# A change to a kernel

A Trainium2 kernel in raw Bass. Each change is traced through the code before it is run; then its result is given, and at the end why.

## The inputs

From the reference program:

~~~python
kernel_name = 'mk_decoder_postln_d1_seqx_r4_ef0be5'
~~~

The reference program's inputs, by name, type and shape:

~~~text
x: float32 [4, 512, 256]
ctx_768: float32 [4, 64, 192]
L0_attn_Wq: float32 [256, 256]
L0_attn_bq: float32 [256]
L0_attn_Wk: float32 [256, 256]
L0_attn_bk: float32 [256]
L0_attn_Wv: float32 [256, 256]
L0_attn_bv: float32 [256]
L0_attn_Wo: float32 [256, 256]
L0_attn_bo: float32 [256]
L0_xattn_w_q: float32 [256, 1024]
L0_xattn_w_k: float32 [192, 1024]
L0_xattn_w_v: float32 [192, 1024]
L0_xattn_w_out: float32 [1024, 256]
L0_xattn_b_out: float32 [256]
L0_ffn_Wg: float32 [8, 256]
L0_ffn_W1: float32 [8, 256, 1024]
L0_ffn_b1: float32 [8, 1024]
L0_ffn_W2: float32 [8, 1024, 256]
L0_ffn_b2: float32 [8, 256]
~~~

## The kernel

This version passes the check below. Parts that the changes do not touch are left out, as marked.

~~~python
import concourse.bass as bass
from concourse import mybir
from contextlib import ExitStack
F32 = mybir.dt.float32
F16 = mybir.dt.float16
I32 = mybir.dt.int32
U32 = mybir.dt.uint32
ALU = mybir.AluOpType
ACT = mybir.ActivationFunctionType
AX = mybir.AxisListType
NB, S, D = 4, 512, 256
T = NB * S
NQ = S // 128
NT = T // 128
DC = D // 128
H, HD = 16, 16
PAIRS = H // 2
GROUPS = H // 4
XH, XD, KV, DCOND = 16, 64, 64, 192
XA = XH * XD
# ... lines 21 to 24 left out
HALVES = SLOTS // 128
EPS = 1e-5
WS = 64.0
XS = 16.0
QS = 4.0
NEG = -60000.0
STACK = 3 * HD
ROWS = 64
def max_items():
    items = []
    for t in range(NQ):
        pairs = max(1, 512 // (128 * (t + 1)))
        if PAIRS % pairs:
            pairs = 1
        items += [(t, par, p, pairs) for par in range(2) for p in range(0, PAIRS, pairs)]
# ... lines 40 to 45 left out
def prepare_steps():
    second = project_steps(1)
    steps = project_steps(0) + [("cT", 0), ("cT", 1), ("W", 0), ("W", 1)] + second[0:2]
    work = [(kind, n, k) for kind, n in [("kv", n) for n in range(4)] for k in range(4)]
    work += [(kind, n, None) for kind, n in second[2:]]
    work += [(kind, n, k) for n in range(2 * NB) for kind in ("A", "VW") for k in range(4)]
    first, last, m = 6, 6 + 16 + 6 + 30, 0
    for at, (kind, n, k) in enumerate(work):
# ... lines 54 to 60 left out
def alpha_steps():
    steps, n = [("s", 0), ("s", 1)], 0
    for u in range(UNITS):
        gr, j = u // NQ, u % NQ
        upto = len(MAXES) * (gr * 10 + (3, 5, 6, 10)[j]) // (10 * GROUPS)
        half = (n + upto + 1) // 2
        if u + 1 < UNITS:
            steps.append(("s", 2 * u + 2))
        steps += [("m", k) for k in range(n, half)]
        if u + 1 < UNITS:
            steps.append(("s", 2 * u + 3))
        if u + 1 < UNITS:
            steps += [("m", k) for k in range(half, upto)]
# ... lines 74 to 76 left out
        if u + 1 == UNITS:
            steps += [("m", k) for k in range(half, upto)]
# ... lines 79 to 88 left out
LOOP = NB - 2
def trip_steps(i):
    skipped = () if not isinstance(i, int) else PROJECT if i < NB - 1 else PROJECT + MAXIMA
    return [step for step in ALPHA + BETA if step[0] not in skipped]
def later(i, n):
    return not isinstance(i, int) or i + n < NB
def run_trips(eng, trip):
    with eng.Fori(0, LOOP) as i:
        trip(i)
    for i in range(LOOP, NB):
        trip(i)
G_KINDS = ("xT", "q", "v", "cT", "m", "mT", "ct", "cx", "o", "xa", "O")
R_KINDS = ("W", "kv", "A", "VW", "s", "S", "T")
P_KINDS = ("Tp",)
class Slots:
    def __init__(self, steps, kinds, banks, full, empty, start):
        self.steps, self.kinds = steps, kinds
        self.banks, self.full, self.empty, self.start = banks, full, empty, start
    def uses(self, i):
        return [step for step in self.steps(i) if step[0] in self.kinds]
    def at(self, i, kind, n):
        use, k = self.uses(i).index((kind, n)), len(self.banks)
        if isinstance(i, int):
            use += sum(len(self.uses(None if j < LOOP else j)) for j in range(i))
            return use % k, use // k + self.start
        assert len(self.uses(i)) % k == 0
        return use % k, i * (len(self.uses(i)) // k) + use // k + self.start
def flat(ap):
    return ap.rearrange("p a b -> p (a b)")
# ... lines 118 to 120 left out
class Projection:
    def __init__(self, nc, k, g, hi_count, s):
        self.nc, self.k, self.g, self.hi_count, self.s = nc, k, g, hi_count, s
    def pe_x(self, pe, i, n, loaded):
        slot, value = self.g.at(i, "xT", n)
        pe.wait_ge(self.s["x_in"], loaded)
        positive(pe, self.g.empty[slot], value)
# ... lines 128 to 132 left out
    def pe_q(self, pe, i, n):
        if n % 4 == 0:
            for c in range(2):
                slot, value = self.g.at(i, "xT", n // 4 * 2 + c)
                pe.wait_ge(self.g.empty[slot], value + 1)
        slot, value = self.g.at(i, "q", n)
        pe.wait_ge(self.g.empty[slot], value)
        w, m, w_hl, xT = n % 4 // 2, n % 2, self.k["w_hl"], self.k["xT"]
        three(self.nc, self.g.banks[slot][:, :], lambda hl, c: w_hl[:, hl, w, c, m * 128:m * 128 + 128],
              lambda hl, c: xT[:, hl, c, :], DC).then_inc(self.g.full[slot], 1)
    def pe_v(self, pe, i, n):
        slot, value = self.g.at(i, "v", n)
        pe.wait_ge(self.g.empty[slot], value)
        w_hl, xT = self.k["w_hl"], self.k["xT"]
        for t in range(2):
            at = (2 * (n % 2) + t) * 128
            last = three(self.nc, self.g.banks[slot][:, t * D:t * D + D], lambda hl, c: xT[:, hl, c, at:at + 128],
                         lambda hl, c: w_hl[:, hl, 2, c, :], DC)
        last.then_inc(self.g.full[slot], 1)
    def act_x(self, act, i, n):
        slot, value = self.g.at(i, "xT", n)
        act.wait_ge(self.g.full[slot], value + 1)
        self.nc.scalar.activation(self.k["xT"][:, 0, n % 2, :], self.g.banks[slot][:, :], ACT.Copy,
                                  scale=XS).then_inc(self.s["hi_done"], 1)
    def act_q(self, act, i, n, before):
        qf = self.k["qf"]
        slot, value = self.g.at(i, "q", n)
        act.wait_ge(self.g.full[slot], value + 1)
        positive(act, self.s["qlo_done"], before + max(n - 1, 0))
        self.nc.scalar.activation(qf[:, n % 2, :], self.g.banks[slot][:, :], ACT.Identity,
                                  bias=self.k["qk_bias"][:, n % 4 // 2, n % 2:n % 2 + 1],
                                  scale=QS / (WS * XS) * (HD ** -0.5 if n % 4 < 2 else 1.0)
                                  ).then_inc(self.g.empty[slot], 1)
    def dve_x(self, dve, i, n):
        slot, _ = self.g.at(i, "xT", n)
        xT = self.k["xT"]
        dve.wait_ge(self.s["hi_done"], self.hi_count(i, "xT", n))
        self.nc.vector.scalar_tensor_tensor(xT[:, 1, n % 2, :], self.g.banks[slot][:, :], XS, xT[:, 0, n % 2, :],
                                            ALU.mult, ALU.subtract).then_inc(self.g.empty[slot], 1)
    def dve_v(self, dve, i, n, copied):
        slot, value = self.g.at(i, "v", n)
        dve.wait_ge(self.g.full[slot], value + 1)
        positive(dve, self.s["v_copied"], copied)
        self.nc.vector.scalar_tensor_tensor(
            self.k["v_next"][:, 2 * (n % 2):2 * (n % 2) + 2, :], self.g.banks[slot][:, :]
            .rearrange("p (t d) -> p t d", t=2), 1.0 / (WS * XS),
            self.k["b_rows"][:, 1:2, :].to_broadcast([128, 2, D]), ALU.mult, ALU.add).then_inc(self.g.empty[slot], 1)
    def dve_q(self, dve, i, n, stored):
        slot, value = self.g.at(i, "q", n)
        if n % 4 == 0:
            positive(dve, self.s["qk_stored"], stored)
        dve.wait_ge(self.g.empty[slot], value + 1)
        self.nc.vector.tensor_copy(self.k["qk"][:, 0, n % 4, :], self.k["qf"][:, n % 2, :]
                                   ).then_inc(self.s["qhi_done"], 1)
    def pool_q(self, pool, n, before):
        qf, qk = self.k["qf"], self.k["qk"]
        pool.wait_ge(self.s["qhi_done"], before + n + 1)
        self.nc.gpsimd.tensor_tensor(qk[:, 1, n % 4, :], qf[:, n % 2, :], qk[:, 0, n % 4, :],
                                     ALU.subtract).then_inc(self.s["qlo_done"], 1)
# ... lines 192 to 194 left out
    def sp_store(self, sp, b):
        for hl in range(2):
            sp.dma_start(self.k["dram"]["qk"][bass.ds(b * 4 * D + hl * 2 * D, 2 * D), :]
                         .rearrange("(m p) s -> p m s", p=128), self.k["qk"][:, hl, :, :]
                         ).then_inc(self.s["qk_stored"], 16)
    def sp_stack(self, sp, b, qs, ks, done):
        rows = self.k["dram"]["qk"][bass.ds(b * 4 * D, 4 * D), :].rearrange(
            "(l t p r d) s -> l t r d p s", l=2, t=2, r=2, d=HD)
        for t, (dst, parts) in enumerate(((qs, (0, 0, 1)), (ks, (0, 1, 0)))):
            for par in range(2):
                for n, hl in enumerate(parts):
                    row = 64 * par + n * HD
                    sp.dma_start(dst[row:row + HD, :, :], rows[hl, t, par, :, :, :]).then_inc(done, 16)
def three(nc, out, left, right, n):
    for k in range(n):
        for m, (a, b) in enumerate(((0, 0), (0, 1), (1, 0))):
            last = nc.tensor.matmul(out, left(a, k), right(b, k), start=(k == 0 and m == 0),
                                    stop=(k == n - 1 and m == 2))
    return last
def score_maxima(nc, k, bank, item, qs, ks):
    t, par, p0, pairs = item
    rows, wide = slice(64 * par, 64 * par + ROWS), 128 * (t + 1)
    for n in range(pairs):
        nc.tensor.matmul(bank[:, n * wide:n * wide + wide], qs[rows, p0 + n, t * 128:t * 128 + 128],
                         ks[rows, p0 + n, 0:wide], start=True, stop=False)
        last = nc.tensor.matmul(bank[:, (n + 1) * wide - 128:(n + 1) * wide], k["ident16"][:, :], k["causal"][:, :],
                                start=False, stop=True)
    return last
def reduce_maxima(nc, k, bank, item):
    t, par, p0, pairs = item
    wide = 128 * (t + 1)
    return nc.vector.tensor_reduce(k["rowmax"][:, t, par * PAIRS + p0:par * PAIRS + p0 + pairs],
                                   bank[:, 0:pairs * wide].rearrange("p (n w) -> p n w", n=pairs), AX.X, ALU.max)
def prepare_block(nc, ctx, dram, keep):
    def sb(name, shape, dt=F32):
        return ctx.enter_context(nc.sbuf_tensor(name, shape, dt))
    def sem(name):
        return ctx.enter_context(nc.semaphore(name))
    ident, ident16, causal = keep["ident"], keep["ident16"], keep["causal"]
    w_hl, qk_bias, b_rows, power = keep["w_hl"], keep["qk_bias"], keep["b_rows"], keep["power"]
    w_f = sb("w_f", [128, 4, DC, D])
# ... lines 236 to 248 stand in the diff
    r = Slots(lambda _: PREPARE, R_KINDS, R, [sem(f"pr_full{i}") for i in range(2)], [sem(f"pr_empty{i}") for i in range(2)], 0)
    g = Slots(lambda _: PREPARE, G_KINDS, G, [sem(f"pg_full{i}") for i in range(4)], [sem(f"pg_empty{i}") for i in range(4)], 0)
    HIS = [step for step in PREPARE if step[0] in ("xT", "W", "kv", "A", "VW")]
    def hi_count(i, kind, n):
        return HIS.index((kind, n)) + 1
    s = {name: sem("p_" + name) for name in ("x_in", "hi_done", "qlo_done", "qhi_done", "qk_stored", "v_copied")}
    hi_done = s["hi_done"]
    w_in = [sem(f"w_in{i}") for i in range(2)]
    wkv_in = [sem(f"wkv_in{i}") for i in range(2)]
# ... lines 258 to 271 stand in the diff
        def tokens(b, dst, done):
            sp.dma_start(dst[:, :, :], dram["x"][b * S:b * S + S, :]
                         .rearrange("(t p) d -> p t d", p=128)).then_inc(done, 16)
        def store(pieces):
            for kind, m in pieces:
                n = PIECES.index((kind, m))
                slot, value = r.at(0, kind, m)
                sp.wait_ge(r.empty[slot], value + 1)
                if kind == "A":
                    c, q = m // 4, m % 4
                    dst = dram["ax"].rearrange("(b p) (l c n) -> p l b c n", p=128, l=2, c=DC)[
# ... lines 283 to 292 stand in the diff
        for n, w in enumerate(("Wq", "Wk", "Wv", "Wo")):
            sp.dma_start(w_f[:, n, :, :], dram[w].rearrange("(c p) n -> p c n", p=128)).then_inc(w_in[n // 2], 16)
            if n == 1:
                sp.dma_start(qk_bias[:, 0, :], dram["bq"]).then_inc(b_in, 16)
                sp.dma_start(qk_bias[:, 1, :], dram["bk"]).then_inc(b_in, 16)
        sp.dma_start(cond[:, :, :], dram["cond"].rearrange("(t p) d -> p t d", p=128)).then_inc(c_in, 16)
# ... lines 299 to 305 stand in the diff
        tokens(0, keep["x_res"], xr_in)
        slot, value = g.at(0, "xT", 1)
        sp.wait_ge(g.full[slot], value + 1)
        tokens(1, keep["x_tok"], s["x_in"])
        sp.wait_ge(s["qlo_done"], 4)
        project.sp_store(sp, 0)
        sp.wait_ge(s["qk_stored"], 32)
        sp.wait_ge(stack_set, 4)
        project.sp_stack(sp, 0, keep["qs_e"], keep["ks_e"], stack_in)
        slot, value = g.at(0, "xT", 3)
        sp.wait_ge(g.full[slot], value + 1)
# ... lines 317 to 321 left out
        before = PREPARE.index(("mT", 1))
        store([step for step in PIECES if PREPARE.index(step) < before])
        for n in range(2):
            slot, value = g.at(0, "mT", n)
            sp.wait_ge(g.empty[slot], value + 1)
        sp.dma_start(dram["m"], keep["neg_maxT"][:, :]).then_inc(m_stored, 16)
        sp.wait_ge(m_stored, 16)
        for par in range(2):
            row = 64 * par + STACK
            sp.dma_start(keep["qs_e"][row:row + 1, :, :], dram["m"][par * PAIRS:(par + 1) * PAIRS, :]
# ... lines 332 to 337 left out
        sp.wait_ge(s["x_in"], 48)
        sp.wait_ge(xr_in, 16)
    @block.gpsimd
    def _(pool):
        P = nc.gpsimd
        P.memset(ident[:, :], 0.0).then_inc(const_step, 1)
        P.memset(causal[:, :], 0.0).then_inc(const_step, 1)
        pool.wait_ge(const_step, 2)
        P.affine_select(out=ident[:, :], in_=ident[:, :], compare_op=ALU.not_equal, fill=1.0, base=0,
                        pattern=[[-1, 128]], channel_multiplier=1).then_inc(const_step, 1)
        P.affine_select(out=causal[:, :], in_=causal[:, :], compare_op=ALU.is_ge, fill=NEG, base=0,
# ... lines 349 to 354 stand in the diff
        P.memset(power[:, 0:NQ], EPS).then_inc(const_step, 1)
        P.memset(power[:, NQ:], -0.5).then_inc(const_step, 1)
# ... lines 357 to 362 stand in the diff
            slot, value = g.at(0, "v", n)
            pool.wait_ge(g.empty[slot], value + 1)
        project.pool_v()
        for n in range(4, 8):
            project.pool_q(pool, n, 0)
    @block.scalar
    def _(act):
        A = nc.scalar
        def hi(out, bank, kind, n, scale):
            slot, value = r.at(0, kind, n)
            act.wait_ge(r.full[slot], value + 1)
            A.activation(out, bank(R[slot]), ACT.Copy, scale=scale).then_inc(hi_done, 1)
        for kind, n in PREPARE:
            if kind == "xT":
                project.act_x(act, 0, n)
                if n == 1:
                    for w in range(2):
                        act.wait_ge(w_in[w], 2 * 16)
                        A.activation(w_hl[:, 0, 2 * w:2 * w + 2, :, :].rearrange("p w c n -> p (w c n)"),
                                     w_f[:, 2 * w:2 * w + 2, :, :].rearrange("p w c n -> p (w c n)"), ACT.Copy,
                                     scale=WS).then_inc(w_hi, 1)
                    act.wait_ge(bias_done, 2)
            elif kind == "q":
                project.act_q(act, 0, n, 0)
            elif kind == "cT":
                slot, value = g.at(0, kind, n)
                act.wait_ge(g.full[slot], value + 1)
                rows = 128 if n == 0 else DCOND - 128
                A.activation(cT[0:rows, n, :], G[slot][0:rows, 0:NB * KV], ACT.Copy).then_inc(g.empty[slot], 1)
# ... lines 392 to 399 stand in the diff
                                 scale=WS).then_inc(wout_hi, 1)
            elif kind in ("A", "VW"):
                use = PIECES.index((kind, n))
                if use >= 4:
                    act.wait_ge(staged[use % 4], use // 4 * 32)
                slot, value = r.at(0, kind, n)
                act.wait_ge(r.full[slot], value + 1)
                if kind == "A":
                    for par in range(2):
                        last = A.activation(piece(use, 0, par), R[slot][:, par, :]
                                            .rearrange("p (x b k) -> p x b k", x=2, b=NB), ACT.Copy, scale=1.0 / XS)
                else:
                    last = A.activation(stage[:, use % 4, 0, :], flat(R[slot][:, :, :]), ACT.Copy, scale=1.0 / XS)
                last.then_inc(hi_done, 1)
            elif kind == "mT":
                slot, value = g.at(0, kind, n)
                act.wait_ge(g.full[slot], value + 1)
                A.activation(keep["neg_maxT"][:, n * 256:n * 256 + 256], G[slot][0:H, 0:256], ACT.Copy, scale=-1.0
                             ).then_inc(g.empty[slot], 1)
    @block.vector
    def _(dve):
        V = nc.vector
        dve.wait_ge(b_in, 2 * 16)
        V.tensor_scalar(qk_bias[:, 0, :], qk_bias[:, 0, :], QS * HD ** -0.5, None, ALU.mult).then_inc(bias_done, 1)
        V.tensor_scalar(qk_bias[:, 1, :], qk_bias[:, 1, :], QS, None, ALU.mult).then_inc(bias_done, 1)
        def lo(out, bank, high, kind, n, scale):
            slot, _ = r.at(0, kind, n)
            dve.wait_ge(hi_done, hi_count(0, kind, n))
            V.scalar_tensor_tensor(out, bank(R[slot]), scale, high, ALU.mult, ALU.subtract).then_inc(r.empty[slot], 1)
        for kind, n in PREPARE:
            if kind == "xT":
                project.dve_x(dve, 0, n)
                if n == 1:
                    for w in range(2):
                        part = slice(2 * w, 2 * w + 2)
                        dve.wait_ge(w_hi, w + 1)
                        V.scalar_tensor_tensor(w_hl[:, 1, part, :, :].rearrange("p w c n -> p (w c n)"),
                                               w_f[:, part, :, :].rearrange("p w c n -> p (w c n)"), WS,
                                               w_hl[:, 0, part, :, :].rearrange("p w c n -> p (w c n)"),
                                               ALU.mult, ALU.subtract).then_inc(w_lo, 1)
            elif kind == "q":
                project.dve_q(dve, 0, n, n // 4 * 32)
            elif kind == "v":
                if n == 0:
                    dve.wait_ge(r_in, 3 * 16)
                project.dve_v(dve, 0, n, n // 2)
            elif kind == "W":
# ... lines 447 to 454 stand in the diff
                                           wout[:, 0, :, :].rearrange("p k n -> p (k n)"),
                                           ALU.mult, ALU.subtract).then_inc(wout_lo, 1)
            elif kind == "A":
                use = PIECES.index((kind, n))
                slot, _ = r.at(0, kind, n)
                dve.wait_ge(hi_done, hi_count(0, kind, n))
                for par in range(2):
                    for x in range(2):
                        last = V.scalar_tensor_tensor(piece(use, 1, par)[:, x, :, :],
                                                      R[slot][:, par, x * NB * KV:(x + 1) * NB * KV]
                                                      .rearrange("p (b k) -> p b k", b=NB), 1.0 / XS,
                                                      piece(use, 0, par)[:, x, :, :], ALU.mult, ALU.subtract)
                last.then_inc(r.empty[slot], 1)
            elif kind == "VW":
                use = PIECES.index((kind, n))
                lo(stage[:, use % 4, 1, :], lambda b: flat(b[:, :, :]), stage[:, use % 4, 0, :], kind, n, 1.0 / XS)
            elif kind == "m":
                slot, value = g.at(0, kind, n)
                dve.wait_ge(g.full[slot], value + 1)
                reduce_maxima(nc, keep, G[slot], MAXES[n]).then_inc(g.empty[slot], 1)
    @block.tensor
    def _(pe):
        M = nc.tensor
        def opened(slots, kind, n):
            slot, value = slots.at(0, kind, n)
            positive(pe, slots.empty[slot], value)
            return slots.banks[slot], slots.full[slot]
        def read(slots, kind, n):
            slot, value = slots.at(0, kind, n)
            pe.wait_ge(slots.empty[slot], value + 1)
        pe.wait_ge(consts, 1)
        for kind, n in PREPARE:
# ... lines 487 to 496 left out
            elif kind == "cT":
                pe.wait_ge(c_in, 16)
                bank, full = opened(g, kind, n)
                rows = 128 if n == 0 else DCOND - 128
                for t in range(KT):
                    last = M.transpose(bank[0:rows, t * 128:t * 128 + 128], cond[:, t, n * 128:n * 128 + rows],
                                       ident[:, :])
                last.then_inc(full, 1)
            elif kind == "W":
                pe.wait_ge(wq_in, 16)
                bank, full = opened(r, kind, n)
                for k in range(4):
                    for c in range(DC):
                        at = k * D + c * 128
                        last = M.transpose(flat(bank[:, :, :])[:, at:at + 128],
                                           wq_f[:, c, (4 * n + k) * 128:(4 * n + k) * 128 + 128], ident[:, :])
                last.then_inc(full, 1)
            elif kind in ("kv", "kv+"):
                n, k = (n, 3) if kind == "kv" else (n // 4, n % 4)
                if k == 0:
                    pe.wait_ge(wkv_in[n // 2], 2 * 16)
# ... lines 518 to 544 stand in the diff
                n, k = (n, 3) if kind == "VW" else (n // 4, n % 4)
                if n == 0 and k == 0:
                    for m in range(2, 4):
                        read(r, "kv", m)
# ... lines 549 to 561 stand in the diff
                if n == 0:
                    pe.wait_ge(stack_in, 12 * 16)
                bank, full = opened(g, kind, n)
                score_maxima(nc, keep, bank, MAXES[n], keep["qs_e"], keep["ks_e"]).then_inc(full, 1)
            elif kind == "mT":
                if n == 0:
                    for m in range(len(MAXES) - 4, len(MAXES)):
                        read(g, "m", m)
                bank, full = opened(g, kind, n)
                for t in range(2):
                    last = M.transpose(bank[0:H, t * 128:t * 128 + 128], keep["rowmax"][:, 2 * n + t, :], ident[:, :])
                last.then_inc(full, 1)
def attention_block(nc, ctx, dram, keep):
    START = 1
    def sb(name, shape, dt=F32):
        return ctx.enter_context(nc.sbuf_tensor(name, shape, dt))
    def sem(name):
        return ctx.enter_context(nc.semaphore(name))
# ... lines 580 to 586 left out
    ctxT = sb("ctxT", [128, 2, DC, S], F16)
    x1 = sb("x1", [128, NQ, D])
    x1_b = sb("x1_b", [128, NQ, D])
    x1T = sb("x1T", [128, 2, DC, S], F16)
# ... lines 591 to 594 left out
    e_x = sb("e_x", [128, NQ, XA])
# ... lines 596 to 598 left out
    pT = sb("pT", [128, 2, 2, PAIRS, 128], F16)
    a_x = sb("a_x", [128, 2, DC, XA], F16)
    vw = sb("vw", [128, 2, PAIRS, D], F16)
    R = [ctx.enter_context(nc.psum_tensor(f"R{i}", [128, 2, 512], F32)) for i in range(2)]
    PV = ctx.enter_context(nc.psum_tensor("PV", [128, 2, 512], F32))
    G = [ctx.enter_context(nc.psum_tensor(f"G{i}", [128, 512], F32)) for i in range(2)]
    r = Slots(trip_steps, R_KINDS, R, [sem(f"r_full{i}") for i in range(2)], [sem(f"r_empty{i}") for i in range(2)],
# ... lines 606 to 613 left out
    def hi_count(i, kind, n):
        if not isinstance(i, int):
            return i * len(HIS) + HIS.index((kind, n)) + 1
        here = [step for step in HIS if step[0] not in PROJECT]
        return LOOP * len(HIS) + (i - LOOP) * len(here) + here.index((kind, n)) + 1
    s = {name: sem(name) for name in ("x_in", "hi_done", "qlo_done", "qhi_done", "qk_stored", "v_copied")}
    hi_done, x_in, v_copied, qk_stored, qlo_done = (s["hi_done"], s["x_in"], s["v_copied"], s["qk_stored"],
# ... lines 621 to 628 left out
    project = Projection(nc, keep, g, hi_count, s)
# ... lines 630 to 632 left out
    def _(sp):
        for free in (g.full[0], g.full[1], g.empty[0], g.empty[1], r.full[0], r.full[1], r.empty[0], r.empty[1],
                     pt.full[0], pt.empty[0],
# ... lines 636 to 641 left out
        def load_vw(b):
            sp.dma_start(vw[:, :, :, :].rearrange("p l k n -> p (l k n)"),
                         dram["vw"][bass.ds(b * 128, 128), :]).then_inc(vw_in, 16)
        load_ax(0)
        load_vw(0)
        def trip(i):
# ... lines 648 to 650 left out
            sp.wait_ge(g.empty[slot], value + 1)
# ... lines 652 to 655 left out
            for par in range(2):
                row = 64 * par + STACK
                sp.dma_start(qs_e[row:row + 1, :, :], dram["m"][par * PAIRS:(par + 1) * PAIRS, :]
                             .unsqueeze(0)).then_inc(stack_e, 16)
            if later(i, 2):
                slot, value = g.at(i, "xT", 1)
                sp.wait_ge(g.full[slot], value + 1)
                sp.dma_start(keep["x_tok"][:, :, :], dram["x"][bass.ds((i + 3) % NB * S, S), :]
                             .rearrange("(t p) d -> p t d", p=128)).then_inc(x_in, 16)
            slot, value = g.at(i, "o", 1)
            sp.wait_ge(g.empty[slot], value + 1)
# ... lines 667 to 680 left out
        for done, count in ((x_in, LOOP * 16 + START), (xr_in, (NB - 1) * 16 + START),
                            (stack_m, LOOP * 12 * 16 + START), (stack_e, (NB - 1) * 14 * 16 + START),
                            (ax_in, NB * 16), (vw_in, NB * 16)):
            sp.wait_ge(done, count)
    @block.gpsimd
    def _(pool):
        P = nc.gpsimd
        def root(i, n):
            pool.wait_ge(var_done, i * 4 + n + 1)
            P.tensor_tensor(rstd[:, 2 * n:2 * n + 2], meanvar[:, 2 * n:2 * n + 2, 1], power[:, 0:2],
                            ALU.add).then_inc(pool_step, 1)
            pool.wait_ge(pool_step, i * 4 + n + 1)
            P.tensor_tensor(rstd[:, 2 * n:2 * n + 2], rstd[:, 2 * n:2 * n + 2], power[:, NQ:NQ + 2],
                            ALU.pow).then_inc(rstd_done, 1)
        def trip(i):
            for n in range(SCORES):
                slot, value = r.at(i, "s", n)
                pool.wait_ge(r.empty[slot], value + 1)
                pool.sem_inc(exp_seen, 1)
                diag = probs[:, n % 4, :, 0:128]
                P.affine_select(out=diag, in_=diag, compare_op=ALU.is_ge, fill=0.0, base=0,
                                pattern=[[0, 2], [1, 128]], channel_multiplier=-1).then_inc(probs_ready, 1)
                if n == SCORES // 2:
                    pool.wait_ge(xr_in, i * 16 + START)
                    P.tensor_tensor(x_res[:, :, :], x_res[:, :, :],
# ... lines 706 to 716 left out
            P.tensor_tensor(x1_b[:, :, :], x1[:, :, :],
                            b_rows[:, 2:3, :].to_broadcast([128, NQ, D]), ALU.add).then_inc(x1b_done, 1)
            for t in range(NQ):
                pool.wait_ge(e_inv, i * NQ + t + 1)
                e3 = e_x[:, t, :].rearrange("p (h k) -> p h k", h=XH)
                P.tensor_tensor(e3, e3, xinv[:, t, :].unsqueeze(2).to_broadcast([128, XH, KV]),
                                ALU.mult).then_inc(e_prob, 1)
# ... lines 724 to 727 left out
    def _(act):
        A = nc.scalar
        def hi(i, kind, n, out, slots, bank, scale):
            slot, value = slots.at(i, kind, n)
            act.wait_ge(slots.full[slot], value + 1)
            A.activation(out, bank(slots.banks[slot]), ACT.Copy, scale=scale).then_inc(hi_done, 1)
        def trip(i):
            def pv_out(gr):
                act.wait_ge(probs_used, i * UNITS + NQ * (gr + 1) + START)
                A.activation(cu[:, gr % 2, :], PV[:, gr % 2, :], ACT.Copy).then_inc(pv_empty[gr % 2], 1)
            for n in range(SCORES):
# ... lines 739 to 743 left out
                A.activation(probs[:, n % 4, :, 0:S - 128 * j], R[slot][:, :, 0:S - 128 * j], ACT.Exp,
                             scale=1.0 / (QS * QS)).then_inc(r.empty[slot], 1)
                if j == 0 and n % 2 == 1 and gr > 0:
                    pv_out(gr - 1)
            hi(i, "cx", 0, ctxT[:, 0, 0, :], g, lambda b: b[:, :], XS)
            pv_out(GROUPS - 1)
            if later(i, 1):
                act.wait_ge(m_stored, i * 16 + START)
                for n in range(2):
                    slot, value = g.at(i, "mT", n)
                    act.wait_ge(g.full[slot], value + 1)
                    A.activation(keep["neg_maxT"][:, n * 256:n * 256 + 256], G[slot][0:H, 0:256], ACT.Copy,
                                 scale=-1.0).then_inc(g.empty[slot], 1)
            if later(i, 2):
                project.act_x(act, i, 0)
            hi(i, "cx", 1, ctxT[:, 0, 1, :], g, lambda b: b[:, :], XS)
# ... lines 760 to 763 left out
            for c in range(DC):
                hi(i, "xa", c, x1T[:, 0, c, :], g, lambda b: b[:, :], XS)
            def x_exp(t):
                slot, value = r.at(i, "S", t)
                act.wait_ge(r.empty[slot], value + 1)
                A.activation(e_x[:, t, :], e_x[:, t, :], ACT.Exp,
                             scale=XD ** -0.5 / (WS * XS)).then_inc(e_exp, 1)
            def p_hi(t):
                slots, kind = turned(t)
                hi(i, kind, t, pT[:, t % 2, 0, :, :].rearrange("p k q -> p (k q)"), slots, lambda b: flat(b[:, :, :]), WS)
# ... lines 774 to 783 left out
    def _(dve):
        V = nc.vector
        STEPS_DVE = GROUPS + 4 + 2 * NQ
        def trip(i):
# ... lines 788 to 792 left out
            def lo(kind, n, out, slots, bank, high, scale):
                slot, _ = slots.at(i, kind, n)
                dve.wait_ge(hi_done, hi_count(i, kind, n))
                V.scalar_tensor_tensor(out, bank(slots.banks[slot]), scale, high, ALU.mult, ALU.subtract
                                       ).then_inc(slots.empty[slot], 1)
            def normalize(gr):
# ... lines 799 to 802 left out
                V.tensor_tensor(ctx_tok[:, :, gr * 64:gr * 64 + 64].rearrange("p t (h d) -> p t h d", h=4),
                                bank[:, :, :, 0:HD], inv[:, gr, :, :].unsqueeze(3).to_broadcast([128, NQ, 4, HD]),
                                ALU.mult).then_inc(g.empty[slot], 1)
# ... lines 806 to 814 left out
            def scaled(n, out, buf, done):
                dve.wait_ge(rstd_done, i * 4 + n + 1)
                for t in range(n % 2 * 2, n % 2 * 2 + 2):
                    at = n // 2 * NQ + t
                    dst = out[:, t:t + 1, :] if out is buf else out[:, bass.ds(i * NQ + t, 1), :]
                    last = V.tensor_scalar(dst, buf[:, t:t + 1, :], meanvar[:, at, 0:1], rstd[:, at:at + 1],
                                           ALU.subtract, ALU.mult)
                last.then_inc(done, 1)
            for kind, n in trip_steps(i):
                if kind == "m":
                    slot, value = g.at(i, kind, n)
                    dve.wait_ge(g.full[slot], value + 1)
                    reduce_maxima(nc, keep, G[slot], MAXES[n]).then_inc(g.empty[slot], 1)
                elif kind == "ct":
                    normalize(n)
                elif kind == "cx":
                    lo("cx", n, ctxT[:, 1, n, :], g, lambda b: b[:, :], ctxT[:, 0, n, :], XS)
# ... lines 832 to 834 left out
            for n in range(2):
                slot, value = g.at(i, "o", n)
                dve.wait_ge(g.full[slot], value + 1)
                V.scalar_tensor_tensor(x1[:, 2 * n:2 * n + 2, :],
                                       G[slot][:, :].rearrange("p (t d) -> p t d", t=2), 1.0 / (WS * XS),
                                       x_res[:, 2 * n:2 * n + 2, :], ALU.mult, ALU.add).then_inc(g.empty[slot], 1)
                dve.wait_ge(g.empty[slot], value + 1)
# ... lines 842 to 847 left out
            for c in range(DC):
                lo("xa", c, x1T[:, 1, c, :], g, lambda b: b[:, :], x1T[:, 0, c, :], XS)
            def x_shift(t):
                slot, value = r.at(i, "S", t)
                dve.wait_ge(r.full[slot], value + 1)
                s3 = flat(R[slot][:, :, :]).rearrange("p (h k) -> p h k", h=XH)
                after(V.tensor_reduce(xmax[:, t, :], s3, AX.X, ALU.max))
                V.tensor_tensor(e_x[:, t, :].rearrange("p (h k) -> p h k", h=XH), s3,
                                xmax[:, t, :].unsqueeze(2).to_broadcast([128, XH, KV]),
                                ALU.subtract).then_inc(r.empty[slot], 1)
# ... lines 858 to 862 left out
            def p_lo(t):
                high = pT[:, t % 2, 0, :, :].rearrange("p k q -> p (k q)")
                slots, kind = turned(t)
                lo(kind, t, pT[:, t % 2, 1, :, :].rearrange("p k q -> p (k q)"), slots, lambda b: flat(b[:, :, :]), high, WS)
            def x_out(t):
                slot, value = g.at(i, "O", t)
                dve.wait_ge(g.full[slot], value + 1)
                V.scalar_tensor_tensor(x2[:, t, :], G[slot][:, 0:D], 1.0 / (WS * WS), x1_b[:, t, :],
                                       ALU.mult, ALU.add).then_inc(g.empty[slot], 1)
                if t % 2 == 1:
                    dve.wait_ge(g.empty[slot], value + 1)
# ... lines 874 to 902 left out
    def _(pe):
        M = nc.tensor
        def trip(i):
            def opened(slots, kind, n):
                slot, value = slots.at(i, kind, n)
                pe.wait_ge(slots.empty[slot], value)
                return slots.banks[slot], slots.full[slot]
            def read(slots, kind, n):
                slot, value = slots.at(i, kind, n)
                pe.wait_ge(slots.empty[slot], value + 1)
            def transposed(kind, c, src):
                bank, full = opened(g, kind, c)
                for t in range(NQ):
                    last = M.transpose(bank[:, t * 128:t * 128 + 128], src[:, t, c * 128:c * 128 + 128], ident[:, :])
                last.then_inc(full, 1)
            def score(n):
# ... lines 919 to 921 left out
                for par in range(2):
                    rows = slice(64 * par, 64 * par + ROWS)
                    last = M.matmul(bank[:, par, 0:S - 128 * j], ks_e[rows, p, 128 * j:128 * j + 128],
# ... lines 925 to 946 left out
            for kind, n in trip_steps(i):
# ... lines 948 to 1005 left out
                elif kind == "O":
# ... lines 1007 to 1011 left out
                    three(nc, bank[:, 0:D], lambda hl, k: pT[:, n % 2, hl, k, :],
                          lambda hl, k: vw[:, hl, k, :], PAIRS).then_inc(full, 1)
        run_trips(nc.tensor, trip)
def expert_block(nc, ctx, dram, keep):
    ident, ident16, z = keep["ident"], keep["ident16"], keep["x2_all"]
    def sb(name, shape, dt=F32):
        return ctx.enter_context(nc.sbuf_tensor(name, shape, dt))
    def sem(name):
        return ctx.enter_context(nc.semaphore(name))
    before = sb("before", [128, 128], F16)
# ... lines 1022 to 1044 left out
    slot = sb("slot", [128, 2, NT], I32)
# ... lines 1046 to 1059 left out
    src = sb("src", [128, 2, HALVES], I32)
    dst = sb("dst", [128, 2, HALVES], I32)
# ... lines 1062 to 1089 left out
    const_step, consts, rt_step, ranks = sem("ec_step"), sem("ec_done"), sem("rt_step"), sem("ranks")
# ... lines 1091 to 1126 left out
    def _(sp):
# ... lines 1128 to 1160 left out
    def _(pool):
        P = nc.gpsimd
        P.memset(before[:, :], 0.0).then_inc(const_step, 1)
        P.memset(ones16[:, :], 1.0).then_inc(const_step, 1)
        P.iota(topi[:, 0, :], pattern=[[1, NE]], base=0, channel_multiplier=0).then_inc(const_step, 1)
        P.iota(eid[:, :], pattern=[[1, TILES]], base=0, channel_multiplier=0).then_inc(const_step, 1)
        P.memset(power[:, 0:NQ], EPS).then_inc(const_step, 1)
        P.memset(power[:, NQ:], -0.5).then_inc(const_step, 1)
        P.iota(iota_i[:, :], pattern=[[1, 128]], base=0, channel_multiplier=0).then_inc(const_step, 1)
        P.iota(token_i[:, :], pattern=[[128, NT]], base=0, channel_multiplier=1).then_inc(const_step, 1)
        P.iota(own_i[:, :], pattern=[[128, TILES * HALVES]], base=0, channel_multiplier=1).then_inc(const_step, 1)
        pool.wait_ge(const_step, 9)
        P.affine_select(out=before[:, :], in_=before[:, :], compare_op=ALU.is_ge, fill=1.0, base=0,
                        pattern=[[-1, 128]], channel_multiplier=1).then_inc(consts, 1)
        P.tensor_copy(iota_e[:, :], topi[:, 0, :]).then_inc(consts, 1)
        P.tensor_copy(iota_t[:, :], eid[:, :]).then_inc(consts, 1)
        P.tensor_copy(iota_r[:, :], iota_i[:, :]).then_inc(consts, 1)
        P.tensor_copy(token_f[:, 0, :], token_i[:, :]).then_inc(consts, 1)
        P.tensor_copy(own_f[:, :], own_i[:, :]).then_inc(consts, 1)
        P.tensor_copy(iota_h[:, :], iota_i[:, 0:TILES * HALVES]).then_inc(consts, 1)
# ... lines 1181 to 1207 left out
        def root(k):
            pool.wait_ge(var_done, k + 1)
            P.tensor_tensor(rstd[:, k % 2, :], meanvar[:, k % 2, :, 1], power[:, 0:NQ], ALU.add).then_inc(pool_step, 1)
            pool.wait_ge(pool_step, k + 1)
            P.tensor_tensor(rstd[:, k % 2, :], rstd[:, k % 2, :], power[:, NQ:], ALU.pow).then_inc(rstd_done, 1)
# ... lines 1213 to 1215 left out
    def _(act):
        A = nc.scalar
        act.wait_ge(wg_in, 16)
        A.activation(wg[:, 0, :, :], wg_f[:, :, :], ACT.Copy, scale=WS).then_inc(wg_hi, 1)
        for n in range(NT // 2 + 1):
            if n < NT // 2:
                A.activation(xhl[:, 2 * n:2 * n + 2, 0:D], z[:, 2 * n:2 * n + 2, :], ACT.Copy,
                             scale=XS).then_inc(x_hi, 1)
# ... lines 1224 to 1228 left out
            A.activation(xT[:, 1, :, :], XBS[1][:, :, :], ACT.Copy).then_inc(lt_act, 1)
        act.wait_ge(gap_done, 1)
        A.activation(gate[:, 1, :], gap[:, :], ACT.Exp).then_inc(gexp_done, 1)
        def w1_high(n, j, q):
# ... lines 1233 to 1235 left out
            A.activation(w1[:, q, 0, :, :].rearrange("p c f -> p (c f)"),
                         w1f[:, q, :, :].rearrange("p c f -> p (c f)"), ACT.Copy, scale=WS).then_inc(w1_hi, 1)
        def step(n, j, q):
# ... lines 1239 to 1252 left out
            A.activation(w2[:, q, 0, :, :].rearrange("p m d -> p (m d)"),
                         w2f[:, q, :, :].rearrange("p m d -> p (m d)"), ACT.Copy, scale=WS).then_inc(w2_hi, 1)
# ... lines 1255 to 1257 left out
    def _(dve):
        V = nc.vector
# ... lines 1260 to 1268 left out
        V.scalar_tensor_tensor(wg[:, 1, :, :], wg_f[:, :, :], WS, wg[:, 0, :, :], ALU.mult,
                               ALU.subtract).then_inc(wg_lo, 1)
        for n in range(NT // 2):
            dve.wait_ge(x_hi, n + 1)
            V.scalar_tensor_tensor(xhl[:, 2 * n:2 * n + 2, D:2 * D], z[:, 2 * n:2 * n + 2, :], XS,
                                   xhl[:, 2 * n:2 * n + 2, 0:D], ALU.mult, ALU.subtract).then_inc(x_lo, 1)
# ... lines 1275 to 1286 left out
        V.tensor_tensor(gap[:, :], top[:, :, 1], top[:, :, 0], ALU.subtract).then_inc(gap_done, 1)
# ... lines 1288 to 1309 left out
        at = 0
# ... lines 1311 to 1339 left out
        V.tensor_scalar(in_half[:, 1, 0:NT, :], in_half[:, 1, 0:NT, :], 2.0, None, ALU.mult).then_inc(placed, 1)
# ... lines 1341 to 1350 left out
        V.tensor_copy(src[:, 0, :], src_f[:, 0:HALVES]).then_inc(src_done, 1)
# ... lines 1352 to 1357 left out
        def ready(n, j, q):
# ... lines 1359 to 1362 left out
            V.tensor_copy(src[:, 1 - q, :], src_f[:, bass.ds(n * HALVES + HALVES, HALVES)]).then_inc(src_done, 1)
            dve.wait_ge(w1_hi, n + 1)
            V.scalar_tensor_tensor(w1[:, q, 1, :, :].rearrange("p c f -> p (c f)"),
                                   w1f[:, q, :, :].rearrange("p c f -> p (c f)"), WS,
                                   w1[:, q, 0, :, :].rearrange("p c f -> p (c f)"),
                                   ALU.mult, ALU.subtract).then_inc(w1_split, 1)
        def output(n, j, q):
# ... lines 1370 to 1373 left out
            V.tensor_copy(dst[:, q, :], dst_f[:, bass.ds(n * HALVES, HALVES)]).then_inc(dst_done, 1)
            dve.wait_ge(b2_done, n + 1)
            dve.wait_ge(y_full, n + 1)
            V.scalar_tensor_tensor(y[:, q, :, :], YB[q][:, :, :], 1.0 / (WS * XS),
                                   wide(b2[:, q, :].unsqueeze(1), 2, D), ALU.mult, ALU.add).then_inc(y_done, 1)
        def step(n, j, q):
            if not is_int(n, 0, 1):
                dve.wait_ge(y_full, n - 1)
            for b in range(4):
                pair = slice(2 * b, 2 * b + 2)
                dve.wait_ge(h_gelu, 4 * n + b + 1)
                V.tensor_scalar(h[:, q, 0, pair, :], hf[:, pair, :], XS, None, ALU.mult).then_inc(h_hi, 1)
                dve.wait_ge(h_hi, 4 * n + b + 1)
                V.scalar_tensor_tensor(h[:, q, 1, pair, :], hf[:, pair, :], XS, h[:, q, 0, pair, :],
                                       ALU.mult, ALU.subtract).then_inc(h_split, 1)
# ... lines 1389 to 1391 left out
            V.scalar_tensor_tensor(w2[:, q, 1, :, :].rearrange("p m d -> p (m d)"),
                                   w2f[:, q, :, :].rearrange("p m d -> p (m d)"), WS,
                                   w2[:, q, 0, :, :].rearrange("p m d -> p (m d)"),
                                   ALU.mult, ALU.subtract).then_inc(w2_split, 1)
# ... lines 1396 to 1426 left out
    def _(pe):
        M = nc.tensor
# ... lines 1429 to 1458 left out
        M.matmul(total, ones16[:, :], hot2, start=True, stop=True).then_inc(ranks, 1)
# ... lines 1460 to 1530 left out
def kernel(**inputs):
# ... lines 1532 to 1535 left out
    arrays, dram = {}, {}
    for name, short in _INS.items():
# ... lines 1538 to 1546 left out
        dram[short] = nc.dram_tensor("in_" + short, a.shape, mybir.dt.from_np(a.dtype), kind="ExternalInput").ap()
    dram["out"] = nc.dram_tensor("out", (T, D), F32, kind="ExternalOutput").ap()
    for name, shape, dt in (("qk", (NB * 4 * D, S), F16), ("m", (H, S), F16), ("ax", (NB * 128, 2 * DC * XA), F16),
                            ("vw", (NB * 128, 2 * PAIRS * D), F16),
                            ("xs", (T, 2 * D), F16), ("ys", (2 * T + TILES * SLOTS, D), F32)):
        dram[name] = nc.dram_tensor("scratch_" + name, shape, dt).ap()
# ... lines 1553 to 1555 left out
~~~

## The check

Each version is built for the chip and then run in the instruction-level simulator with its race detector on. The run must end, and the outputs must be finite and agree with the reference within bounds. A version can fail by a data race, a semaphore race, a deadlock, NaN or inf, wrong values, a read of memory that it has not written, or a refusal by the build. The simulator fills memory that was never written with NaN and refuses most reads of bytes that still belong to an earlier tile. The race detector takes semaphore waits and drains, with what follows from them, as order. Queue order serves between TensorE's matmuls and transposes, except in the row-tile case below; on another engine it does not order a compute instruction's write after an earlier compute instruction's read, whatever the distance. It also counts as data races, when nothing orders them, two engines on one PSUM bank and 32-partition quadrant, reads included; two matmuls from different row tiles of one tiling mode into one bank and quadrant; and two Pool instructions in which different Q7 cores both read or both write the same 16 partitions, the cores being counted from each operand's start partition. A wait on an engine's compute instruction covers its earlier compute instructions. Most reads of SBUF or PSUM bytes last written under another tensor's name are refused, padding included.

## Change 1, to the kernel above

~~~diff
--- before.py
+++ after.py
@@ -236,13 +236,14 @@
     wq_f = sb("wq_f", [128, DC, XA])
     wqT = sb("wqT", [128, 2, PAIRS, D], F16)
     wkv = sb("wkv", [128, 2, XA])
-    wkv2 = sb("wkv2", [DCOND - 128, 2, XA])
+    wkv2 = sb("wkv2", [128, 2, XA])
     wout_f = sb("wout_f", [128, PAIRS, D])
     wout = sb("wout", [128, 2, PAIRS, D], F16)
     KT = NB * KV // 128
     cond = sb("cond", [128, KT, DCOND])
     cT = sb("cT", [128, 2, NB * KV])
-    kvT = sb("kvT", [128, 2, 2, PAIRS, NB * KV], F16)
+    k_diag = sb("k_diag", [128, 2, PAIRS, 2, NB * KV], F16)
+    v_diag = sb("v_diag", [128, 2, PAIRS, NB, 2, KV], F16)
     stage = sb("stage", [128, 4, 2, 1024], F16)
     R = [ctx.enter_context(nc.psum_tensor(f"prR{i}", [128, 2, 512], F32)) for i in range(2)]
     G = [ctx.enter_context(nc.psum_tensor(f"prG{i}", [128, 512], F32)) for i in range(4)]
@@ -258,14 +259,21 @@
     b_in, r_in, c_in, wq_in, wo_in = sem("b_in"), sem("r_in"), sem("c_in"), sem("wq_in"), sem("wo_in")
     const_step, consts = sem("const_step"), sem("consts")
     w_hi, w_lo, wout_hi, wout_lo = sem("w_hi"), sem("w_lo"), sem("wout_hi"), sem("wout_lo")
-    stack_set = sem("stack_set")
+    stack_set, pad_set, diag_set = sem("stack_set"), sem("pad_set"), sem("diag_set")
     bias_done, stack_in, next_in = sem("bias_done"), sem("stack_in"), sem("next_in")
     m_stored, m_in, xr_in = sem("pm_stored"), sem("pm_in"), sem("pxr_in")
     staged = [sem(f"staged{i}") for i in range(4)]
     project = Projection(nc, keep, g, hi_count, s)
     PIECES = [step for step in PREPARE if step[0] in ("A", "VW")]
     def piece(use, hl, par):
-        return stage[:, use % 4, hl, :].rearrange("p (b r x k) -> p r x b k", b=NB, r=2, x=2)[:, par, :, :, :]
+        return stage[:, use % 4, hl, :].rearrange("p (b x r k) -> p r x b k", b=NB, r=2, x=2)[:, par, :, :, :]
+    def diagonal(n, hl, par):
+        rows, pairs = slice(64 * par, 64 * par + 64), slice(n % 2 * 4, n % 2 * 4 + 4)
+        if n < 2:
+            return rows, k_diag[rows, hl, pairs, par, :]
+        return rows, v_diag[rows, hl, pairs, :, par, :].rearrange("p k b n -> p (k b) n")
+    def diagonal_in(n, slot, rows):
+        return flat(R[slot][rows, :, :]).rearrange("p (k n) -> p k n", n=NB * KV if n < 2 else KV)
     block = ctx.enter_context(nc.Block())
     @block.sync
     def _(sp):
@@ -283,10 +291,10 @@
                         :, :, :, c, q * 256:q * 256 + 256]
                     src = stage[:, n % 4, :, :].rearrange("p l (b n) -> p l b n", b=NB)
                 else:
-                    b, par = m // 2, m % 2
-                    dst = dram["vw"][b * 128:b * 128 + 128, :].rearrange("p (l q r n) -> p l q r n", l=2, q=4, r=2)[
-                        :, :, :, par, :]
-                    src = stage[:, n % 4, :, :].rearrange("p l (q n) -> p l q n", q=4)
+                    b, half = m // 2, m % 2
+                    dst = dram["vw"][b * 128:b * 128 + 128, :].rearrange("p (l h n) -> p l h n", l=2, h=2)[
+                        :, :, half:half + 1, :]
+                    src = stage[:, n % 4, :, :].rearrange("p l (h n) -> p l h n", h=1)
                 for hl in range(2):
                     sp.dma_start(dst[:, hl, :, :], src[:, hl, :, :]).then_inc(staged[n % 4], 16)
         tokens(0, keep["x_tok"], s["x_in"])
@@ -299,7 +307,7 @@
         sp.dma_start(wq_f[:, :, :], dram["w_q"].rearrange("(c p) n -> p c n", p=128)).then_inc(wq_in, 16)
         for n, w in enumerate(("w_k", "w_v")):
             sp.dma_start(wkv[:, n, :], dram[w][0:128, :]).then_inc(wkv_in[n], 16)
-            sp.dma_start(wkv2[:, n, :], dram[w][128:DCOND, :]).then_inc(wkv_in[n], 16)
+            sp.dma_start(wkv2[0:DCOND - 128, n, :], dram[w][128:DCOND, :]).then_inc(wkv_in[n], 16)
         for n, b in enumerate(("bo", "bv", "b_out")):
             sp.dma_start(b_rows[:, n, :], dram[b].partition_broadcast(128)).then_inc(r_in, 16)
         sp.dma_start(wout_f[:, :, :], dram["w_out"].rearrange("(k p) n -> p k n", p=128)).then_inc(wo_in, 16)
@@ -349,6 +357,8 @@
                         pattern=[[-1, 128]], channel_multiplier=1).then_inc(const_step, 1)
         pool.wait_ge(const_step, 4)
         P.tensor_copy(ident16[:, :], ident[:, :]).then_inc(consts, 1)
+        P.memset(cT[DCOND - 128:, 1, :], 0.0).then_inc(pad_set, 1)
+        P.memset(wkv2[DCOND - 128:, :, :], 0.0).then_inc(pad_set, 1)
         P.memset(keep["qs_e"][:, :, :], 0.0).then_inc(stack_set, 1)
         P.memset(keep["ks_e"][:, :, :], 1.0).then_inc(stack_set, 1)
         P.memset(keep["v_aug"][:, :, :, :], 1.0).then_inc(const_step, 1)
@@ -357,6 +367,11 @@
         pool.wait_ge(const_step, 7)
         P.memset(keep["qs_m"][:, :, :], 0.0).then_inc(stack_set, 1)
         P.memset(keep["ks_m"][:, :, :], 1.0).then_inc(stack_set, 1)
+        for par in range(2):
+            others = slice(64 - 64 * par, 128 - 64 * par)
+            for hl in range(2):
+                P.memset(k_diag[others, hl, :, par, :], 0.0).then_inc(diag_set, 1)
+                P.memset(v_diag[others, hl, :, :, par, :].rearrange("p k b n -> p (k b) n"), 0.0).then_inc(diag_set, 1)
         for n in range(4):
             project.pool_q(pool, n, 0)
         for n in range(2):
@@ -392,8 +407,12 @@
             elif kind == "W":
                 hi(wqT[:, 0, n * 4:n * 4 + 4, :].rearrange("p k n -> p (k n)"), lambda b: flat(b[:, :, :]), kind, n, WS)
             elif kind == "kv":
-                hi(kvT[:, 0, n // 2, n % 2 * 4:n % 2 * 4 + 4, :].rearrange("p k n -> p (k n)"),
-                   lambda b: flat(b[:, :, :]), kind, n, XS)
+                slot, value = r.at(0, kind, n)
+                act.wait_ge(r.full[slot], value + 1)
+                for par in range(2):
+                    rows, out = diagonal(n, 0, par)
+                    last = A.activation(out, diagonal_in(n, slot, rows), ACT.Copy, scale=XS)
+                last.then_inc(hi_done, 1)
                 if n == 1:
                     act.wait_ge(wo_in, 16)
                     A.activation(wout[:, 0, :, :].rearrange("p k n -> p (k n)"), flat(wout_f[:, :, :]), ACT.Copy,
@@ -447,8 +466,13 @@
                 lo(wqT[:, 1, n * 4:n * 4 + 4, :].rearrange("p k n -> p (k n)"), lambda b: flat(b[:, :, :]),
                    wqT[:, 0, n * 4:n * 4 + 4, :].rearrange("p k n -> p (k n)"), kind, n, WS)
             elif kind == "kv":
-                part = kvT[:, :, n // 2, n % 2 * 4:n % 2 * 4 + 4, :].rearrange("p l k n -> p l (k n)")
-                lo(part[:, 1, :], lambda b: flat(b[:, :, :]), part[:, 0, :], kind, n, XS)
+                slot, _ = r.at(0, kind, n)
+                dve.wait_ge(hi_done, hi_count(0, kind, n))
+                for par in range(2):
+                    rows, out = diagonal(n, 1, par)
+                    last = V.scalar_tensor_tensor(out, diagonal_in(n, slot, rows), XS, diagonal(n, 0, par)[1],
+                                                  ALU.mult, ALU.subtract)
+                last.then_inc(r.empty[slot], 1)
                 if n == 1:
                     dve.wait_ge(wout_hi, 1)
                     V.scalar_tensor_tensor(wout[:, 1, :, :].rearrange("p k n -> p (k n)"), flat(wout_f[:, :, :]), WS,
@@ -518,27 +542,29 @@
                     if n == 0:
                         read(g, "cT", 0)
                         read(g, "cT", 1)
+                        pe.wait_ge(pad_set, 2)
                     opened(r, "kv", n)
                 p, slot = n % 2 * 4 + k, r.at(0, "kv", n)[0]
                 out = flat(R[slot][:, :, :])[:, k * NB * KV:(k + 1) * NB * KV]
                 M.matmul(out, wkv[:, n // 2, p * 128:p * 128 + 128], cT[:, 0, :], start=True, stop=False)
-                last = M.matmul(out, wkv2[:, n // 2, p * 128:p * 128 + 128], cT[0:DCOND - 128, 1, :],
+                last = M.matmul(out, wkv2[:, n // 2, p * 128:p * 128 + 128], cT[:, 1, :],
                                 start=False, stop=True)
                 if k == 3:
                     last.then_inc(r.full[slot], 1)
             elif kind in ("A", "A+"):
                 n, k = (n, 3) if kind == "A" else (n // 4, n % 4)
                 if n == 0 and k == 0:
+                    pe.wait_ge(diag_set, 8)
                     for m in range(2):
                         read(r, "W", m)
                         read(r, "kv", m)
                 if k == 0:
                     opened(r, "A", n)
                 c, q, x, par = n // 4, n % 4, k // 2, k % 2
-                half, p = slice(64 * par, 64 * par + 64), 2 * q + x
+                p = 2 * q + x
                 last = three(nc, R[r.at(0, "A", n)[0]][:, par, x * NB * KV:(x + 1) * NB * KV],
-                             lambda hl, _: wqT[half, hl, p, c * 128:c * 128 + 128],
-                             lambda hl, _: kvT[half, hl, 0, p, :], 1)
+                             lambda hl, _: wqT[:, hl, p, c * 128:c * 128 + 128],
+                             lambda hl, _: k_diag[:, hl, p, par, :], 1)
                 if k == 3:
                     last.then_inc(r.full[r.at(0, "A", n)[0]], 1)
             elif kind in ("VW", "VW+"):
@@ -549,13 +575,10 @@
                     pe.wait_ge(wout_lo, 1)
                 if k == 0:
                     opened(r, "VW", n)
-                b, par = n // 2, n % 2
-                rows = slice(64 * par, 64 * par + 64)
-                for p in (2 * k, 2 * k + 1):
-                    at = 64 * (p % 2)
-                    last = three(nc, flat(R[r.at(0, "VW", n)[0]][:, :, :])[at:at + 64, p // 2 * D:p // 2 * D + D],
-                                 lambda hl, _: kvT[rows, hl, 1, p, b * KV:b * KV + KV],
-                                 lambda hl, _: wout[rows, hl, p, :], 1)
+                b, p = n // 2, n % 2 * 4 + k
+                last = three(nc, flat(R[r.at(0, "VW", n)[0]][:, :, :])[:, k * D:k * D + D],
+                             lambda hl, _: v_diag[:, hl, p, b, :, :].rearrange("p r n -> p (r n)"),
+                             lambda hl, _: wout[:, hl, p, :], 1)
                 if k == 3:
                     last.then_inc(r.full[r.at(0, "VW", n)[0]], 1)
             elif kind == "m":
~~~

### Trace

1. Hunks in order.
- Buffers: `wkv2` grows to 128 partitions; `kvT` is replaced by `k_diag` [128,2,8,2,256] and `v_diag` [128,2,8,4,2,64], F16.
- New semaphores `pad_set`, `diag_set`; `piece` reorders `stage` to (b x r k); new helpers `diagonal`, `diagonal_in`.
- `store`: VW pieces go to `dram["vw"]` by `half`.
- The `wkv2` DMA writes rows 0:64 only.
- Pool: memsets of `cT[64:,1,:]` and `wkv2[64:]` (`pad_set`); eight memsets of off-diagonal blocks (`diag_set`).
- ScalarE and VectorE "kv": two instructions each, one per 64-partition half of `R[slot]`.
- TensorE: "kv" waits on `pad_set` and contracts 128 rows; "A" waits on `diag_set` and uses 128 rows; "VW" becomes one `three` per k.

2. Space. `kvT` took 2·2·8·256·2 = 16 KiB per partition. `k_diag` takes 2·8·2·256·2 = 16 KiB and `v_diag` 2·8·4·2·64·2 = 16 KiB, so growth is 16 KiB. `wkv2` already reserved its 8 KiB on all partitions. Printed prepare buffers in KiB: `w_f` 8, `wq_f` 8, `wqT` 8, `wkv` 8, `wkv2` 8, `wout_f` 8, `wout` 8, `cond` 1.5, `cT` 2, diagonals 32, `stage` 16, total 107.5. The `keep` allocations are left out, so the full total cannot be formed.

3. Padding. Does the wider second kv matmul read unwritten bytes? `cT[0:64,1,:]` comes from ScalarE (`rows = DCOND - 128` = 64), covered by `read(g, "cT", 1)`. Rows 64:128 come from the memset. `wkv2[0:64,n,:]` comes from the DMA under `wkv_in[n // 2]` ≥ 32, rows 64:128 from the second memset. `pe.wait_ge(pad_set, 2)` at n=0, k=0 needs both increments, and there are only two. The memsets touch partitions disjoint from the DMA and the ScalarE copy. Zero times zero adds nothing to the sum.

4. Pool neighbours of the pad memsets. Is there a Q7 conflict? The check counts two Pool instructions in which different cores, counted from each operand's start partition, both write the same 16 partitions. The pad memsets start at partition 64, so core 0 writes partitions 64:80. They follow `P.tensor_copy(ident16[:, :], ident[:, :])`, which starts at partition 0, where core 4 writes partitions 64:80. The next line, `P.memset(keep["qs_e"][:, :, :], 0.0)`, covers rows up to 127 (`score_maxima` reads `slice(64 * par, 64 * par + ROWS)`) from partition 0, so core 4 again writes 64:80. The last Pool wait before is `const_step` ≥ 4 and the next is `const_step` ≥ 7. Copy, pad memsets and `qs_e` memset all lie between them with no wait. The rule as stated names partitions, not bytes or tensors, so different tensors do not close it. The Trainium skill page "GPSIMD Engine Reference" states that consecutive Pool instructions are no barrier between cores, so queue order gives nothing. The conditions of the rule are met.

5. Diagonal memsets. par=0: `others` = 64:128, four memsets, core 0 on 64:80. par=1: `others` = 0:64, core 0 on 0:16; disjoint from par=0. They follow `qs_m` and `ks_m` memsets that start at partition 0, after `const_step` ≥ 7 with no wait between: core 4 against core 0 on 64:80 again. After them, `pool_q` writes `qk[:, 1, n % 4, :]` from partition 0 and waits only on `qhi_done`, a VectorE semaphore that no `diag_set` wait precedes for "q" 0. This is a second instance of the pattern in step 4. In the printed passing code every Pool operand starts at partition 0, so the pattern is new.

6. ScalarE and VectorE on "kv". For n=0,1 `diagonal` gives `k_diag[rows, hl, pairs, par, :]`, shape [64,4,256], and `diagonal_in` gives [64,4,256]. For n=2,3 it merges "(k b)": k steps 512 elements, b steps 128 with count 4, so the merge is regular, shape [64,16,64], matching 1024/64 = 16 on the PSUM side. PSUM column order is k·256 + b·64 + kv, the same order. Do these writes meet the memsets? The memsets write the other rows at index `par`; the copies write rows `64*par` at index `par`, so on one partition the two differ in the `par` index and the bytes are disjoint. VectorE waits on `hi_done` from the last activation, which covers the earlier one, so the two engines never share the bank. `hi_done` and `r.empty` still rise once per step, leaving `hi_count` valid. The VectorE operands all start on `rows`, with one PSUM input and one SBUF input.

7. "A" matmuls. `diag_set` gets 2·2·2 = 8 increments; the wait is for 8. For par=0, `k_diag[:, hl, p, 0, :]` holds keys on rows 0:64 and zeros on 64:128, so the 128-row contraction with `wqT[:, hl, p, ...]` equals the old half contraction. Output [128,256] at `R[:, par, x*256:...]` stays in one bank. x=0 completes before x=1 starts its group in that bank; the Trainium skill page "PSUM — Partial Sum Buffer" says a first matmul clears bits, not data, so the finished x=0 columns survive.

8. "VW" layout. Old: output rows `64*(p%2)`, column block p//2, stored at index q·2+par: block j = 2q+par held, on row half h, head 2(2q+h)+par. For q=0: block 0 held heads 0 and 2, block 1 heads 1 and 3. New: lhsT `v_diag[:, hl, p, b, :, :]` is [128,128] with columns (r n), block diagonal, so output row half r is head 2p+r. Piece n has p = n%2·4+k at column k·256; the store puts it at half·1024 + k·256 = p·256. Block p holds heads 2p, 2p+1. The steps matching `pe.wait_ge(diag_set, 8)` for `v_diag` come earlier on TensorE only if "A" 0 precedes "VW" 0; `work` lists "A" before "VW" for each n, so it does.

9. Does "A" agree with the new VW order? Old column within q: r·128 + x·64 + k, head 2(2q+x)+r, so 128-column block 2q+r held heads with x=0,1: heads 0 and 2 in block 0, as in old VW. New: x·128 + r·64 + k, block 2q+x = p holds heads 2p+r. This matches step 8. The softmax is per 64 columns and "O" pairs `pT[..., k, :]` with `vw[:, hl, k, :]`, so both sides moved together. `piece` keeps shape [128,x,b,k] after selecting r.

10. Weighing. Data layout, counts and cross-engine waits close in steps 3 and 6 to 9; space is open only through unprinted lines, with modest growth. The remaining fault is in steps 4 and 5: Pool writes starting at partition 64 stand beside Pool writes starting at partition 0 with no wait, so cores 0 and 4 write partitions 64:80 unordered. It arises on every schedule and early, at the `cT` pad memset. If the detector required the same bytes as well, the version would pass. By the rule as stated, the forecast is a data race.

Verdict before the run: it fails with a data race (chance of passing: 42 in 100).

### Result

The version failed with a data race.

~~~text
RaceCondition: Serialization hazard (Pool instruction with Q7 core 4 writing SBUF partitions 64-79 then Pool instruction with Q7 core 0 writing SBUF partitions 64-79): the earlier instruction is Pool instruction #10 and engine Pool is only synchronized with Pool instructions through #9 when the current instruction issues; two Q7 cores both reading, or both writing, the same 16 SBUF partitions at the same time can corrupt data and hang the Pool engine (seen on trn2 hardware). Make the Pool engine wait for the earlier instruction's completion before it issues the current one.
Earlier instruction:
I-181 :  PL TensorCopy wait:S[const_step]>=4 out=[dt.float16@ident16_set:[[128, 128], [1, 128]]] in=[dt.float32@ident_set:[[128, 128], [1, 128]]]  update:S[consts]++1
Current instruction:
I-182 :  PL Memset out=[dt.float32@cT_set+33024:[[512, 64], [1, 256]]] mode=Const constant=0  update:S[pad_set]++1
~~~

## Trying a fix

Step 4 found it: Pool instruction #10, the `ident16` copy, puts core 4 on partitions 64-79, and the `cT` pad memset puts core 0 there while Pool is synchronized only through #9. Steps 4 and 5 place the same slip before `qs_e`, before the diagonal memsets and before `pool_q`.

~~~diff
--- before.py
+++ after.py
@@ -358,6 +358,8 @@
         pool.wait_ge(const_step, 4)
         P.tensor_copy(ident16[:, :], ident[:, :]).then_inc(consts, 1)
+        pool.wait_ge(consts, 1)
         P.memset(cT[DCOND - 128:, 1, :], 0.0).then_inc(pad_set, 1)
         P.memset(wkv2[DCOND - 128:, :, :], 0.0).then_inc(pad_set, 1)
+        pool.wait_ge(pad_set, 2)
         P.memset(keep["qs_e"][:, :, :], 0.0).then_inc(stack_set, 1)
         P.memset(keep["ks_e"][:, :, :], 1.0).then_inc(stack_set, 1)
@@ -368,4 +370,5 @@
         P.memset(keep["qs_m"][:, :, :], 0.0).then_inc(stack_set, 1)
         P.memset(keep["ks_m"][:, :, :], 1.0).then_inc(stack_set, 1)
+        pool.wait_ge(stack_set, 4)
         for par in range(2):
             others = slice(64 - 64 * par, 128 - 64 * par)
@@ -373,4 +376,5 @@
                 P.memset(k_diag[others, hl, :, par, :], 0.0).then_inc(diag_set, 1)
                 P.memset(v_diag[others, hl, :, :, par, :].rearrange("p k b n -> p (k b) n"), 0.0).then_inc(diag_set, 1)
+        pool.wait_ge(diag_set, 8)
         for n in range(4):
             project.pool_q(pool, n, 0)
~~~

Each switch between a start at partition 64 and one at 0 now has a wait: `consts` 1, `pad_set` 2, `stack_set` 4, `diag_set` 8. All counts come from earlier Pool instructions, so no deadlock arises. The two diagonal groups touch disjoint partitions and need no wait between them. No space is added. A value or layout fault hidden by the early stop remains possible, but steps 6 to 9 close most of that, so passing is likely. Chance of passing: 86 in 100.

The patched version passed the check.

The run confirms that the four waits together clear the reported race and that nothing hidden behind it fails the check; the version was not run on a chip. No run tested the last three waits alone. The patch cures the fault and keeps the whole change, giving up overlap between Pool instructions. "Each switch between a start at partition 64 and one at 0 now has a wait" is false: par=0 to par=1 has none, safely, since their partitions are disjoint.

## Why change 1 failed

The deciding rule is the check's, repeated in the message: different Q7 cores writing the same 16 partitions with no wait between them is a race, whatever the tensors. The copy stood in the passing kernel too; its printed Pool neighbours all start at partition 0, so the cores matched.

The message reports that this pattern can corrupt data and hang the Pool engine, as seen on trn2. No chip run was made.

The trace in hindsight. The forecast was right, and step 4 decided it. The result settles step 10's doubt: the detector needs no shared bytes or tensor. The further places in steps 4 and 5 were not reported, since the run stopped earlier; the patched version puts a wait at each. Step 2 left the space total open because the `keep` allocations are left out; the build accepted it. Step 4's claim about `qs_e` needs no printed shape: the memset takes the whole tensor, and `score_maxima` reads its rows up to 127 of SBUF's 128 partitions. The layouts of steps 6 to 9 stand unchanged in the patched version, and its outputs agreed with the reference.

To carry over. When a change puts Pool instructions whose operands start at different partitions near each other, number the cores of each operand from its own start. Compare each instruction with the earlier Pool instructions whose completion no Pool wait or drain yet covers, and with the later ones in the same way. Where different cores both read, or both write, the same 16 partitions, a wait that covers the earlier instruction or an explicit drain is needed, even when the tensors differ; a wait that does not cover it, such as the one on `qhi_done` in `pool_q`, does not serve.
